# Sparse-attention plus tensor-train FFN block: a sixth qs slot, bias rows prepared inside the main loop, split residual reload, bound arguments in the P·V matmuls

A Trainium2 kernel in raw Bass for eight cores, reviewed for correctness before it was run.

## The reference

~~~python
import numpy as np
import jax
import jax.numpy as jnp
def _softmax(x, axis=-1):
    return jax.nn.softmax(x, axis=axis)
def _gelu(x):
    return jax.nn.gelu(x, approximate=True)
def _silu(x):
    return jax.nn.silu(x)
def _sigmoid(x):
    return jax.nn.sigmoid(x)
def _layernorm(x, axis=-1, eps=1e-5):
    m = jnp.mean(x, axis=axis, keepdims=True)
    v = jnp.var(x, axis=axis, keepdims=True)
    return (x - m) / jnp.sqrt(v + eps)
def _scatter_add(tgt, idx, src, axis=0):
    return tgt.at[idx].add(src)
def _segment_sum(src, seg, n):
    return jax.ops.segment_sum(src, seg, n)
kernel_name = 'mk_sandwich_d1_jaxref_1024_6fd208'
def setup_inputs(seed: int = 0):
    np.random.seed(seed)
    _w = jnp.asarray
    def _L0_attn_setup():
        import jax, jax.numpy as jnp
        import numpy as np
        _DENSE_LOCAL_W = 32
        _DYADIC = [48, 64, 96, 128, 192, 256, 384, 512, 768, 1024, 1536]
        OFFSETS = sorted(set(range(_DENSE_LOCAL_W + 1)) | set(_DYADIC))
        B, N, D, H = (2, 4096, 1024, 16)
        HD = D // H
        NEG = -1e+30
        def _shift(t, o):
            if o == 0:
                return t
            n = t.shape[2]
            return jnp.pad(t, ((0, 0), (0, 0), (o, 0), (0, 0)))[:, :, :n]
        key = jax.random.key(seed)
        ks = jax.random.split(key, 9)
        alphas = jnp.linspace(0.2, 2.0, H)
        delta = jnp.log1p(jnp.asarray(OFFSETS, dtype=jnp.float32))
        pos_bias = -delta[:, None] * alphas[None, :]
        return {'x': jax.random.normal(ks[0], (B, N, D), jnp.float32), 'qkv_w': jax.random.normal(ks[1], (3 * D, D), jnp.float32) * 0.02, 'qkv_b': jax.random.normal(ks[2], (3 * D,), jnp.float32) * 0.01, 'out_w': jax.random.normal(ks[3], (D, D), jnp.float32) * 0.02, 'out_b': jnp.zeros((D,), jnp.float32), 'gate_w': jax.random.normal(ks[4], (D, D), jnp.float32) * 0.02, 'gate_b': jnp.zeros((D,), jnp.float32), 'pos_bias': pos_bias, 'scale_embed': jax.random.normal(ks[5], (len(OFFSETS), HD), jnp.float32) * 0.02, 'if_gain': 1.0 + jax.random.normal(ks[6], (H,), jnp.float32) * 0.05}
    _L0_attn_in = _L0_attn_setup()
    def _L0_ffn_setup():
        import jax, jax.numpy as jnp
        import numpy as np
        OUT_FEATURES = 512
        IN_FEATURES = 512
        def _unfold_tt(G1, G2):
            W = jnp.einsum('abcd,cefg->abefdg', G1, G2)
            return W.reshape(OUT_FEATURES, IN_FEATURES)
        key = jax.random.key(seed)
        ks = jax.random.split(key, 5)
        std = np.sqrt(2.0 / IN_FEATURES).astype(np.float32)
        x = jax.random.normal(ks[0], (8, 4096, 2 * IN_FEATURES), dtype=jnp.float32)
        G1_R = jax.random.uniform(ks[1], (1, 32, 4, 32), jnp.float32, -std, std)
        G2_R = jax.random.uniform(ks[2], (4, 16, 1, 16), jnp.float32, -std, std)
        G1_I = jax.random.uniform(ks[3], (1, 32, 4, 32), jnp.float32, -std, std)
        G2_I = jax.random.uniform(ks[4], (4, 16, 1, 16), jnp.float32, -std, std)
        bias_real = jnp.zeros((OUT_FEATURES,), jnp.float32)
        bias_imag = jnp.zeros((OUT_FEATURES,), jnp.float32)
        return {'x': x, 'G1_R': G1_R, 'G2_R': G2_R, 'G1_I': G1_I, 'G2_I': G2_I, 'bias_real': bias_real, 'bias_imag': bias_imag}
    _L0_ffn_in = _L0_ffn_setup()
    _d = {
        "L0_attn_x": _L0_attn_in["x"],
        "L0_attn_qkv_w": _L0_attn_in["qkv_w"],
        "L0_attn_qkv_b": _L0_attn_in["qkv_b"],
        "L0_attn_out_w": _L0_attn_in["out_w"],
        "L0_attn_out_b": _L0_attn_in["out_b"],
        "L0_attn_gate_w": _L0_attn_in["gate_w"],
        "L0_attn_gate_b": _L0_attn_in["gate_b"],
        "L0_attn_pos_bias": _L0_attn_in["pos_bias"],
        "L0_attn_scale_embed": _L0_attn_in["scale_embed"],
        "L0_attn_if_gain": _L0_attn_in["if_gain"],
        "L0_ffn_G1_R": _L0_ffn_in["G1_R"],
        "L0_ffn_G2_R": _L0_ffn_in["G2_R"],
        "L0_ffn_G1_I": _L0_ffn_in["G1_I"],
        "L0_ffn_G2_I": _L0_ffn_in["G2_I"],
        "L0_ffn_bias_real": _L0_ffn_in["bias_real"],
        "L0_ffn_bias_imag": _L0_ffn_in["bias_imag"],
    }
    _x0 = _d["L0_attn_x"]
    _d["L0_attn_x"] = jax.random.normal(jax.random.fold_in(jax.random.key(seed), 1), (2, 8192, 1024), dtype=_x0.dtype)
    del _x0
    return _d
def reference(L0_attn_x, L0_attn_qkv_w, L0_attn_qkv_b, L0_attn_out_w, L0_attn_out_b, L0_attn_gate_w, L0_attn_gate_b, L0_attn_pos_bias, L0_attn_scale_embed, L0_attn_if_gain, L0_ffn_G1_R, L0_ffn_G2_R, L0_ffn_G1_I, L0_ffn_G2_I, L0_ffn_bias_real, L0_ffn_bias_imag):
    def _L0_attn_ref(x, qkv_w, qkv_b, out_w, out_b, gate_w, gate_b, pos_bias, scale_embed, if_gain):
        import jax, jax.numpy as jnp
        import numpy as np
        _DENSE_LOCAL_W = 32
        _DYADIC = [48, 64, 96, 128, 192, 256, 384, 512, 768, 1024, 1536]
        OFFSETS = sorted(set(range(_DENSE_LOCAL_W + 1)) | set(_DYADIC))
        B, N, D, H = (2, 4096, 1024, 16)
        HD = D // H
        NEG = -1e+30
        def _shift(t, o):
            if o == 0:
                return t
            n = t.shape[2]
            return jnp.pad(t, ((0, 0), (0, 0), (o, 0), (0, 0)))[:, :, :n]
        b, n, d = x.shape
        qkv = x @ qkv_w.T + qkv_b
        q, k, v = jnp.split(qkv, 3, axis=-1)
        heads = lambda t: t.reshape(b, n, H, HD).transpose(0, 2, 1, 3)
        q, k, v = (heads(q), heads(k), heads(v))
        inv = 1.0 / jnp.sqrt(jnp.asarray(HD, x.dtype))
        qs = jnp.einsum('bhnd,od->bhno', q, scale_embed)
        pos = jnp.arange(n)
        logits = []
        for i, o in enumerate(OFFSETS):
            qk = jnp.einsum('bhnd,bhnd->bhn', q, _shift(k, o))
            lg = qk * inv * (1.0 + qs[..., i]) + pos_bias[i][None, :, None]
            lg = jnp.where(pos[None, None, :] >= o, lg, NEG)
            logits.append(lg)
        logits = jnp.stack(logits, axis=-1)
        p = jax.nn.softmax(logits, axis=-1)
        out = jnp.zeros_like(q)
        for i, o in enumerate(OFFSETS):
            out = out + p[..., i][..., None] * _shift(v, o)
        out = out * if_gain[None, :, None, None]
        out_flat = out.transpose(0, 2, 1, 3).reshape(b, n, d)
        gate = jax.nn.sigmoid(x @ gate_w.T + gate_b)
        return out_flat * gate @ out_w.T + out_b
    def _L0_ffn_ref(x, G1_R, G2_R, G1_I, G2_I, bias_real, bias_imag):
        import jax, jax.numpy as jnp
        import numpy as np
        OUT_FEATURES = 512
        IN_FEATURES = 512
        def _unfold_tt(G1, G2):
            W = jnp.einsum('abcd,cefg->abefdg', G1, G2)
            return W.reshape(OUT_FEATURES, IN_FEATURES)
        W_real = _unfold_tt(G1_R, G2_R)
        W_imag = _unfold_tt(G1_I, G2_I)
        x_real, x_imag = jnp.split(x, 2, axis=-1)
        out_real = x_real @ W_real.T - x_imag @ W_imag.T + bias_real
        out_imag = x_real @ W_imag.T + x_imag @ W_real.T + bias_imag
        return jnp.concatenate([out_real, out_imag], axis=-1)
    x = L0_attn_x
    x = x + _layernorm(_L0_attn_ref(_layernorm(x, axis=-1), L0_attn_qkv_w, L0_attn_qkv_b, L0_attn_out_w, L0_attn_out_b, L0_attn_gate_w, L0_attn_gate_b, L0_attn_pos_bias, L0_attn_scale_embed, L0_attn_if_gain), axis=-1)
    x = x + _layernorm(_L0_ffn_ref(_layernorm(x, axis=-1), L0_ffn_G1_R, L0_ffn_G2_R, L0_ffn_G1_I, L0_ffn_G2_I, L0_ffn_bias_real, L0_ffn_bias_imag), axis=-1)
    return x
~~~

## The kernel before

This version failed with a data race:

~~~text
RaceCondition: Single-core race (core 0)
READ(rw1) without proper synchronization with prior op WRITE(rw1) which is Activation instruction #269, but this READ is only synchronized with Activation instructions through #263.
Prior Instruction I-8077 : ACT TensorCopy out=[dt.float16@rw1_set+5888:[[8192, 128], [44, 2], [88, 8], [1, 44]]] in=[dt.float32@ps_set+3072:[[4096, 128], [512, 2], [1, 352]]]  update:S[s_scalar]++1
Current Instruction I-6715 : DVE TensorScalarPtr out=[dt.float32@rx_set:[[3072, 128], [44, 16], [1, 33]]] in=[dt.float16@rw1_set+5888:[[8192, 128], [44, 16], [1, 33]], 1, dt.float16@rw1_set+16:[[8192, 128], [49, 16], [1, 33]]] op0=AluOpType.add reverse0=False op1=AluOpType.mult reverse1=False apply_transpose=False is_tensor_scalar_addr=False is_scalar_tensor_tensor=True is_tensor_tensor_scan=False negate_second_output=False  update:S[s_vector]++1
~~~

~~~python
import contextlib
from collections import defaultdict
import numpy as np
import concourse.bass as bass
import concourse.mybir as mybir
from concourse.bass_utils import run_bass_kernel_spmd
F32 = mybir.dt.float32
F16 = mybir.dt.float16
AF = mybir.ActivationFunctionType
ALU = mybir.AluOpType
AX = mybir.AxisListType
B, N, D, H, HD = 2, 8192, 1024, 16, 64
TOK, HALO, TOT = 2048, 1536, 3584
NG = TOT // 512
NQ = TOK // 128
NU = 16
DENSE = list(range(33))
DYAD = [48, 64, 96, 128, 192, 256, 384, 512, 768, 1024, 1536]
OIDX = {o: i for i, o in enumerate(DENSE + DYAD)}
SLOT_OFF = [32 - s for s in range(33)] + [48] + \
           [256, 192, 128, 64] + [1536, 1024, 512] + [384, 96] + [768]
NS = len(SLOT_OFF)
CGROUPS = [(34, 4, 40, 2), (38, 3, 0, 16), (41, 2, 36, 9), (43, 1, 24, 1)]
LRUN, CRUN = 49, 47
WK = 112
ROW = H * WK
SKEW = ROW + 1
IMG = 2048
IMGSKEW = IMG + 16
UNIT = 128 * IMGSKEW
IMGSIZE = 16 * UNIT + 48 * IMG
NEG = -30000.0
ENGINES = ("sync", "tensor", "vector", "scalar", "gpsimd")
class Queues:
    def __init__(self):
        self.q = {e: [] for e in ENGINES}
        self.count = defaultdict(int)
    def op(self, eng, fn, *waits, done=True):
        tok = None
        if done:
            self.count[eng] += 1
            tok = (eng, self.count[eng])
        self.q[eng].append((fn, waits, tok, 1))
        return tok
    def dma(self, eng, slot, out, in_, *waits):
        self.count[slot] += 16
        tok = (slot, self.count[slot])
        self.q[eng].append((lambda e: e.dma_start(out=out, in_=in_), waits, tok, 16))
        return tok
    def emit(self, nc, stack):
        sems = {s: stack.enter_context(nc.semaphore("s_" + s)) for s in self.count}
        with nc.Block() as block:
            for eng in ENGINES:
                def body(e, ops=self.q[eng]):
                    seen = {}
                    for fn, waits, tok, amount in ops:
                        for w in waits:
                            if w is not None and seen.get(w[0], 0) < w[1]:
                                e.wait_ge(sems[w[0]], w[1])
                                seen[w[0]] = w[1]
                        if fn is None:
                            continue
                        ins = fn(e)
                        if tok is not None:
                            ins.then_inc(sems[tok[0]], amount)
                on_engine(block, eng)(body)
def on_engine(block, eng):
    return {"sync": block.sync, "tensor": block.tensor, "vector": block.vector,
            "scalar": block.scalar, "gpsimd": block.gpsimd}[eng]
def sv(h, off, *dims, p0=0, np_=128):
    pitch = h.shape[1]
    return bass.AP(h, p0 * pitch + off, [[pitch, np_]] + [list(d) for d in dims])
def build_program():
    nc = bass.Bass("TRN2", target_bir_lowering=False)
    t = {}
    def din(name, shape, dtype=F32):
        t[name] = nc.dram_tensor(name, shape, dtype, kind="ExternalInput")
    def dint(name, shape, dtype=F16):
        t[name] = nc.dram_tensor(name, shape, dtype, kind="Internal")
    din("xs", [TOT, D])
    for w in ("wk", "wq", "wg"):
        din(w, [4, 128, 2048])
    din("wv", [2, 128, 4096])
    din("wo", [128, 8192])
    din("kbc", [128, 8]); din("qbc", [128, 8]); din("gbc", [128, 8]); din("vbc", [128, 8])
    din("ifg", [128, 8])
    din("ob2", [2, D]); din("fb2", [2, D]); din("rowsel", [2, 1])
    din("se2", [128, NS]); din("ident", [128, 128])
    din("pbm", [NU, 128, H * NS], F16)
    din("g1", [2, 4, 128, 128]); din("g2", [2, 128, 64])
    t["out"] = nc.dram_tensor("out", [TOK, D], F32, kind="ExternalOutput")
    dint("vimg", [TOT * D])
    dint("simg", [NQ * 128 * SKEW + 64])
    dint("cimg", [NU * 128 * ROW + 64])
    dint("plimg", [IMGSIZE])
    dint("pcimg", [IMGSIZE])
    dint("wbimg", [128 * 8192])
    es = contextlib.ExitStack()
    qs_ = Queues()
    op, dma = qs_.op, qs_.dma
    def sb(name, cols, dtype=F16):
        return es.enter_context(nc.sbuf_tensor(name, [128, cols], dtype))
    rk = sb("rk", 8 * TOT)
    rq = sb("rq", 8 * TOK)
    ry = sb("ry", 5 * 4096)
    rw0, rw1, rw2 = sb("rw0", 8192), sb("rw1", 8192), sb("rw2", 8192)
    rx = sb("rx", 3 * 1024, F32)
    rt = sb("rt", 2 * 1024)
    rv = sb("rv", 2 * 1024)
    rs = sb("rs", 2 * ROW)
    idb = sb("idb", 128)
    seb = sb("seb", NS)
    sel = sb("sel", 128)
    cst = sb("cst", 48, F32)
    stt_ = sb("stt", 96, F32)
    smx = sb("smx", 48, F32)
    ps = es.enter_context(nc.psum_tensor("ps", [128, 4096], F32))
    ph = ps.bitcast(F16)
    kbc, qbc, gbc, vbc, hifg = (cst[:, 8 * i:8 * i + 8] for i in range(5))
    epsc = cst[:, 40:41]
    bank = [None] * 8
    zt = rq
    z0 = op("gpsimd", lambda e: e.memset(zt[:, 0:4096], 0.0))
    op("vector", lambda e: e.memset(epsc, 1e-5))
    cl = []
    for i, nm in enumerate(("kbc", "qbc", "gbc", "vbc", "ifg")):
        cl.append(dma("scalar", "cl", cst[:, 8 * i:8 * i + 8], t[nm].ap()))
    idf = sv(rx, 2048, [1, 128])
    sef = sv(rx, 2048 + 128, [1, NS])
    dma("scalar", "cl", idf, t["ident"].ap())
    cl = dma("scalar", "cl", sef, t["se2"].ap())
    cid = op("vector", lambda e: e.tensor_copy(idb[:], idf), cl)
    cse = op("vector", lambda e: e.tensor_scalar(seb[:], sef, 8.0, None, ALU.mult), cl)
    op("vector", lambda e: e.tensor_scalar(qbc, qbc, 0.125, None, ALU.mult), cl)
    op("vector", lambda e: e.tensor_scalar(gbc, gbc, 0.5, None, ALU.mult), cl)
    cc = op("vector", lambda e: e.tensor_scalar(hifg, hifg, 0.5, None, ALU.mult), cl)
    wkt, wvt, wqt = {}, {}, {}
    for c in range(4):
        wkt[c] = dma("gpsimd", f"wk{c}", rw0[:, c * 2048:(c + 1) * 2048], t["wk"].ap()[c])
    for c in range(2):
        wvt[c] = dma("gpsimd", f"wv{c}", rw2[:, c * 4096:(c + 1) * 4096], t["wv"].ap()[c])
    for c in range(4):
        wqt[c] = dma("gpsimd", f"wq{c}", rw1[:, c * 2048:(c + 1) * 2048], t["wq"].ap()[c])
    zl = None
    for name in ("plimg", "pcimg"):
        o = 0
        while o < IMGSIZE:
            n = min(128 * 4096, IMGSIZE - o) // 128
            zl = dma("gpsimd", "zero", bass.AP(t[name], o, [[n, 128], [1, n]]), zt[:, 0:n], z0)
            o += 128 * n
    WB = 4 * 4096
    ryf = ry.bitcast(F32)
    acc, tmp, g1s = (sv(ryf, WB // 2 + o, [1, 512]) for o in (0, 512, 1024))
    accw = sv(ryf, WB // 2, [16, 32], [1, 16])
    tmpw = sv(ryf, WB // 2 + 512, [16, 32], [1, 16])
    w16 = [sv(ry, WB + 3072 + i * 512, [1, 512]) for i in range(2)]
    g2t = dma("gpsimd", "g2", stt_[:, 32:96], t["g2"].ap()[0])
    tk, w16free, wi = None, [None, None], 0
    wbt = []
    for ri in range(2):
        if ri == 1:
            g2t = dma("gpsimd", "g2", stt_[:, 32:96], t["g2"].ap()[1], tk)
        g1t = dma("gpsimd", "g1", sv(ryf, WB // 2 + 1024, [128, 4], [1, 128]),
                  bass.AP(t["g1"], ri * 4 * 128 * 128, [[128, 128], [128 * 128, 4], [1, 128]]), tk)
        for ic in range(4):
            for c in range(4):
                a = sv(ryf, WB // 2 + 1024 + ic * 128 + c * 32, [1, 32], [0, 16])
                b = sv(stt_, 32 + c * 16, [0, 32], [1, 16])
                dst = accw if c == 0 else tmpw
                tk = op("gpsimd", lambda e, o_=dst, a_=a, b_=b: e.tensor_tensor(o_, a_, b_, ALU.mult),
                        g1t, g2t, tk)
                if c:
                    tk = op("gpsimd", lambda e: e.tensor_tensor(acc, acc, tmp, ALU.add), tk)
            outs = [(1.0, [(ic, 0), (4 + ic, 1)])] if ri == 0 else \
                   [(1.0, [(ic, 1)]), (-1.0, [(4 + ic, 0)])]
            last = tk
            for sign, places in outs:
                s = wi % 2
                wi += 1
                c16 = op("gpsimd", lambda e, o_=w16[s], g=sign: e.tensor_scalar(o_, acc, g, 0.0, ALU.mult, ALU.add),
                         last, w16free[s])
                for icg, oh in places:
                    w16free[s] = dma("gpsimd", f"wb{s}",
                                     bass.AP(t["wbimg"], icg * 1024 + oh * 512, [[8192, 128], [1, 512]]),
                                     w16[s], c16)
                tk = c16
    wbt = list(w16free)
    scratch_free = wbt
    xtok, xfree, y1t_tok, y1t_free = {}, [cse, cse, cse], {}, [None, None]
    y1tok, y1free = {}, [None] * 4
    trfree = [None]
    def x_load(tt):
        if tt < NG * 4:
            xtok[tt] = dma("sync", f"x{tt % 3}", rx[:, (tt % 3) * 1024:(tt % 3 + 1) * 1024],
                           bass.AP(t["xs"], tt * 128 * D, [[D, 128], [1, D]]), xfree[tt % 3])
    def stats(src0, src1, base, *waits):
        st = [stt_[:, base:base + 6], stt_[:, base + 6:base + 12]]
        op("vector", lambda e: e.bn_stats(st[0], src0), *waits, done=False)
        b1 = op("vector", lambda e: e.bn_stats(st[1], src1))
        a = op("vector", lambda e: e.bn_aggr(stt_[:, base + 12:base + 14], stt_[:, base:base + 12]), b1)
        return a
    def ln_1(tt):
        x = rx[:, (tt % 3) * 1024:(tt % 3 + 1) * 1024]
        base = (tt % 2) * 16
        a = stats(x[:, 0:512], x[:, 512:1024], base, xtok[tt])
        return op("scalar", lambda e: e.activation(stt_[:, base + 14:base + 15], stt_[:, base + 13:base + 14],
                                                   AF.Sqrt, bias=epsc), a)
    def ln_2(tt, sq):
        x = rx[:, (tt % 3) * 1024:(tt % 3 + 1) * 1024]
        y = rt[:, (tt % 2) * 1024:(tt % 2 + 1) * 1024]
        base = (tt % 2) * 16
        rstd, nmr, mean = (stt_[:, base + k:base + k + 1] for k in (14, 15, 12))
        r = op("vector", lambda e: e.reciprocal(rstd, rstd), sq)
        m = op("vector", lambda e: e.tensor_scalar(nmr, mean, rstd, -1.0, ALU.mult, ALU.mult), r)
        n = op("scalar", lambda e: e.activation(y, x, AF.Identity, bias=nmr, scale=rstd), m, y1t_free[tt % 2])
        y1t_tok[tt] = n
        xfree[tt % 3] = n
        x_load(tt + 3)
    def ln_3(tt):
        g = tt // 4
        y = rt[:, (tt % 2) * 1024:(tt % 2 + 1) * 1024]
        for c in range(8):
            tp = op("tensor", lambda e, c=c: e.transpose(ph[:, 3 * 1024 + c * 128:3 * 1024 + (c + 1) * 128],
                                                         y[:, c * 128:(c + 1) * 128], idb[:]),
                    y1t_tok[tt], trfree[0], cid, done=(c == 7))
        y1t_free[tt % 2] = tp
        dst = sv(ry, (g % 4) * 4096 + (tt % 4) * 128, [512, 8], [1, 128])
        src = sv(ph, 3 * 1024, [128, 8], [1, 128])
        trfree[0] = op("vector", lambda e: e.tensor_copy(dst, src), tp, y1free[g % 4])
        y1tok[tt] = trfree[0]
    pjn = [0]
    kev, qev = {}, {}
    vst = [None, None]
    vtok = {}
    def pj_bank():
        b = pjn[0] % 3
        pjn[0] += 1
        return b
    def fm_chunk(w, wt, g, oc, evict, slot=None):
        b = pj_bank()
        sl = g % 4 if slot is None else slot
        for ic in range(8):
            wof = (oc // 2) * 2048 + ic * 256 + (oc % 2) * 128
            mm = op("tensor", lambda e, ic=ic, wof=wof: e.matmul(
                ps[:, b * 512:(b + 1) * 512], w[:, wof:wof + 128],
                ry[:, sl * 4096 + ic * 512:sl * 4096 + (ic + 1) * 512], start=(ic == 0), stop=(ic == 7)),
                wt[oc // 2], bank[b], *(y1tok[4 * g + j] for j in range(4)), done=(ic == 7))
        bank[b] = evict(ps[:, b * 512:(b + 1) * 512], mm)
        return mm
    def k_chunk(g, oc):
        def ev(src, mm):
            kev[g, oc] = op("scalar", lambda e: e.activation(
                rk[:, oc * TOT + g * 512:oc * TOT + (g + 1) * 512], src, AF.Identity, bias=kbc[:, oc:oc + 1]), mm, cc)
            return kev[g, oc]
        return fm_chunk(rw0, wkt, g, oc, ev)
    def q_chunk(g, oc):
        def ev(src, mm):
            qev[g, oc] = op("scalar", lambda e: e.activation(
                rq[:, oc * TOK + (g - 3) * 512:oc * TOK + (g - 2) * 512], src, AF.Identity,
                bias=qbc[:, oc:oc + 1], scale=0.125), mm, cc, zl)
            return qev[g, oc]
        return fm_chunk(rw1, wqt, g, oc, ev)
    def v_chunk(tt, half, eng):
        g, s = tt // 4, tt % 2
        b = pj_bank()
        src = ps[:, b * 512:(b + 1) * 512]
        for ic in range(8):
            yo = (g % 4) * 4096 + ic * 512 + (tt % 4) * 128
            mm = op("tensor", lambda e, ic=ic, yo=yo: e.matmul(
                src, ry[:, yo:yo + 128], rw2[:, half * 4096 + ic * 512:half * 4096 + (ic + 1) * 512],
                start=(ic == 0), stop=(ic == 7)), wvt[half], bank[b], y1tok[tt], done=(ic == 7))
        dst = rv[:, s * 1024 + half * 512:s * 1024 + (half + 1) * 512]
        if eng == "scalar":
            bank[b] = op("scalar", lambda e: e.copy(dst, src), mm, vst[s])
        else:
            bank[b] = op("vector", lambda e: e.tensor_copy(dst, src), mm, vst[s])
        vtok[tt, half] = bank[b]
        if half == 1:
            vst[s] = dma("sync", f"v{s}", bass.AP(t["vimg"], tt * 128 * D, [[D, 128], [1, D]]),
                         rv[:, s * 1024:(s + 1) * 1024], vtok[tt, 0], vtok[tt, 1])
            vdone[tt] = vst[s]
        return mm
    vdone = {}
    qkn, rsn = [0], [0]
    rsfree = [None, None]
    sdone, cdone = {}, {}
    rstok = {}
    def qk_pair():
        b = 4 + 2 * (qkn[0] % 2)
        qkn[0] += 1
        return b
    def evict(eng, dst, src, *waits):
        if eng == "scalar":
            return op("scalar", lambda e: e.copy(dst, src), *waits)
        return op("vector", lambda e: e.tensor_copy(dst, src), *waits)
    def s_chunk(b, slot, c8, eng, mm):
        dst = sv(rs, slot * ROW + c8 * 8 * WK, [WK, 2], [2 * WK, 4], [1, WK])
        src = sv(ps, b * 512, [512, 2], [WK, 4], [1, WK])
        bank[b] = bank[b + 1] = evict(eng, dst, src, mm, rsfree[slot])
        return bank[b]
    def local_chunk(qt, c8, eng):
        slot = (rsn[0] // 2) % 2
        rsn[0] += 1
        b = qk_pair()
        g = 3 + qt // 4
        n0 = qt * 128
        for hpl in range(4):
            hp = 4 * c8 + hpl
            for hb in range(2):
                for r in range(2):
                    mm = op("tensor", lambda e, hp=hp, hpl=hpl, hb=hb, r=r: e.matmul(
                        ps[hb * 64:(hb + 1) * 64, (b + r) * 512 + hpl * WK:(b + r) * 512 + (hpl + 1) * WK],
                        rq[r * 64:(r + 1) * 64, hp * TOK + n0 + hb * 64:hp * TOK + n0 + hb * 64 + 64],
                        rk[r * 64:(r + 1) * 64, hp * TOT + HALO + n0 + hb * 64 - 48:
                           hp * TOT + HALO + n0 + hb * 64 + 64],
                        start=True, stop=True, tile_position=(r * 64, hb * 64)),
                        bank[b], bank[b + 1], kev[g, hp], qev[g, hp], done=(hpl == 3 and hb == 1 and r == 1))
        rstok[c8] = s_chunk(b, slot, c8, eng, mm)
        if c8 == 1:
            for hb in range(2):
                rsfree[slot] = dma("sync", f"s{slot}",
                                   bass.AP(t["simg"], (qt * 128 + hb * 64) * SKEW, [[ROW, 64], [1, ROW]]),
                                   rs[hb * 64:(hb + 1) * 64, slot * ROW:(slot + 1) * ROW], rstok[0], rstok[1])
            sdone[qt] = rsfree[slot]
    for i in range(3):
        x_load(i)
    for tt in range(4):
        ln_2(tt, ln_1(tt))
        ln_3(tt)
    for g in range(NG):
        nxt, sq = {}, {}
        qk = [(qt, c8) for qt in range((g - 4) * 4, (g - 3) * 4) for c8 in range(2)] if g >= 4 else []
        for i in range(16):
            j, k = i // 4, i % 4
            if g + 1 < NG:
                tt = 4 * (g + 1) + j
                if k == 0:
                    sq[j] = ln_1(tt)
                elif k == 1:
                    ln_2(tt, sq[j])
                elif k == 3:
                    ln_3(tt)
            if i < 8:
                mm = k_chunk(g, i)
            elif g < 3:
                mm = v_chunk(4 * g + (i - 8) // 2, i % 2, "scalar")
            else:
                mm = q_chunk(g, i - 8)
            if i % 2 == 1 and qk:
                local_chunk(*qk.pop(0), "vector")
        if g < 3:
            y1free[g % 4] = mm
    lastk = mm
    for qt in range(12, 16):
        for c8 in range(2):
            local_chunk(qt, c8, "vector" if c8 == 0 else "scalar")
    wgt = {}
    for c in range(4):
        wgt[c] = dma("gpsimd", f"wg{c}", rw0[:, c * 2048:(c + 1) * 2048], t["wg"].ap()[c], lastk)
    LB = [rw1[:, i * 784:(i + 1) * 784] for i in range(2)]
    CB = [rw1[:, 1568 + i * 752:1568 + (i + 1) * 752] for i in range(2)]
    PM = [rw1[:, 3072 + i * 704:3072 + (i + 1) * 704] for i in range(2)]
    PP = [rw1[:, 4480 + i * 704:4480 + (i + 1) * 704] for i in range(2)]
    QS = [rw1[:, 5888 + i * 704:5888 + (i + 1) * 704] for i in range(3)] + \
         [rt[:, i * 704:(i + 1) * 704] for i in range(2)]
    TB = [rx[:, i * 704:(i + 1) * 704] for i in range(2)]
    TH = [rx[:, 1408 + i * 512:1408 + (i + 1) * 512] for i in range(2)]
    NQS = len(QS)
    qsfree = [lastk] * NQS
    qstok = {}
    s1done, pdone, scat = {}, {}, {}
    gath = {}
    def coarse_qk(u, c8):
        slot = (rsn[0] // 2) % 2
        rsn[0] += 1
        b = qk_pair()
        for hpl in range(4):
            hp = 4 * c8 + hpl
            for k in range(2):
                for r in range(2):
                    mm = op("tensor", lambda e, hp=hp, hpl=hpl, k=k, r=r: e.matmul(
                        ps[k * 64:(k + 1) * 64, (b + r) * 512 + hpl * WK:(b + r) * 512 + (hpl + 1) * WK],
                        sv(rq, hp * TOK + 2 * u + k, [32, 64], p0=r * 64, np_=64),
                        sv(rk, hp * TOT + 2 * u + k, [32, WK], p0=r * 64, np_=64),
                        start=True, stop=True, tile_position=(r * 64, k * 64)),
                        bank[b], bank[b + 1], kev[6, 7], qev[6, 7], done=(hpl == 3 and k == 1 and r == 1))
        rstok[c8] = s_chunk(b, slot, c8, "scalar", mm)
        if c8 == 1:
            rsfree[slot] = dma("sync", f"s{slot}", bass.AP(t["cimg"], u * 128 * ROW, [[ROW, 128], [1, ROW]]),
                               rs[:, slot * ROW:(slot + 1) * ROW], rstok[0], rstok[1])
            cdone[u] = rsfree[slot]
        return mm
    def coarse_qs(u):
        b = qk_pair()
        for hp in range(8):
            for k in range(2):
                for r in range(2):
                    mm = op("tensor", lambda e, hp=hp, k=k, r=r: e.matmul(
                        ps[k * 64:(k + 1) * 64, (b + r) * 512 + hp * NS:(b + r) * 512 + (hp + 1) * NS],
                        sv(rq, hp * TOK + 2 * u + k, [32, 64], p0=r * 64, np_=64),
                        seb[r * 64:(r + 1) * 64, :], start=True, stop=True, tile_position=(r * 64, k * 64)),
                        bank[b], bank[b + 1], cse, done=(hp == 7 and k == 1 and r == 1))
        s = u % NQS
        dst = sv(QS[s].tensor, QS[s].offset, [NS, 2], [2 * NS, 8], [1, NS])
        src = sv(ps, b * 512, [512, 2], [NS, 8], [1, NS])
        bank[b] = bank[b + 1] = qstok[u] = evict("scalar", dst, src, mm, qsfree[s])
        return mm
    def gather(v):
        s = v % 2
        for k in range(2):
            gl = dma("sync", f"gl{s}",
                     sv(rw1, s * 784, [LRUN, 16], [1, LRUN], p0=k * 64, np_=64),
                     bass.AP(t["simg"], (2 * v + k) * SKEW, [[32 * SKEW, 64], [WK, 16], [1, LRUN]]),
                     *(sdone[q] for q in range(NQ)), s1done.get(v - 2), lastk)
        for k in range(2):
            gc = dma("sync", f"gc{s}",
                     sv(rw1, 1568 + s * 752, [CRUN, 16], [1, CRUN], p0=k * 64, np_=64),
                     bass.AP(t["cimg"], (2 * v + k) * 64 * ROW, [[SKEW, 64], [WK, 16], [1, CRUN]]),
                     cdone[v], s1done.get(v - 2))
        gp = dma("gpsimd", f"gp{s}", PM[s], t["pbm"].ap()[v], s1done.get(v - 2), lastk)
        gath[v] = (gl, gc, gp)
    mxd, Zd, rzd = (smx[:, 16 * i:16 * i + 16] for i in range(3))
    expt = {}
    def softmax(v):
        s = v % 2
        L, C, P_, T, Q = LB[s], CB[s], PP[s], TB[s], QS[v % NQS]
        T3 = T.rearrange("p (h s) -> p h s", h=16)
        gl, gc, gp = gath[v]
        def logits(slot0, n, src, first):
            o_ = sv(rx, T.offset + slot0, [NS, 16], [1, n])
            q_ = sv(Q.tensor, Q.offset + slot0, [NS, 16], [1, n])
            return op("vector", lambda e: e.scalar_tensor_tensor(o_, q_, 1.0, src, ALU.add, ALU.mult),
                      *first)
        w = (gl, gc, qstok[v], scat.get(v - 2), pdone.get(v - 2))
        logits(0, 33, sv(rw1, L.offset + 16, [LRUN, 16], [1, 33]), w)
        logits(33, 1, sv(rw1, L.offset, [LRUN, 16], [1, 1]), ())
        for s0, n, p0, st in CGROUPS:
            a = logits(s0, n, sv(rw1, C.offset + p0, [CRUN, 16], [st, n]), ())
        qsfree[v % NQS] = a
        s1done[v] = op("vector", lambda e: e.tensor_tensor(T, T, PM[s], ALU.add), a, gp)
        m = op("vector", lambda e: e.tensor_reduce(mxd, T3, AX.X, ALU.max), s1done[v])
        mb = sv(smx, 0, [1, 16], [0, NS])
        d = op("vector", lambda e: e.tensor_tensor(T3, T3, mb, ALU.subtract), m)
        x = op("scalar", lambda e: e.activation(T, T, AF.Exp), d)
        z = op("vector", lambda e: e.tensor_reduce(Zd, T3, AX.X, ALU.add), x)
        rz = op("vector", lambda e: e.reciprocal(rzd, Zd), z)
        po = P_.rearrange("p (s h) -> p s h", h=16)
        ti = sv(rx, T.offset, [1, NS], [NS, 16])
        rb = sv(smx, 32, [0, NS], [1, 16])
        pdone[v] = op("vector", lambda e: e.tensor_tensor(po, ti, rb, ALU.mult), rz, scat.get(v - 2))
    def scatter(v):
        P_ = PP[v % 2]
        sem = f"sc{v % 2}"
        for k in range(2):
            c = 2 * v + k
            dma("sync", sem, bass.AP(t["plimg"], c * IMGSKEW + 16 * IMG, [[32 * IMGSKEW, 64], [IMG, 33], [1, 16]]),
                P_[k * 64:(k + 1) * 64, 0:528].rearrange("p (s h) -> p s h", h=16), pdone[v], zl)
            dma("sync", sem, bass.AP(t["plimg"], c * IMGSKEW, [[32 * IMGSKEW, 64], [1, 16]]),
                P_[k * 64:(k + 1) * 64, 528:544])
        for s0, n, p0, st in CGROUPS:
            scat[v] = dma("sync", sem,
                          bass.AP(t["pcimg"], v * UNIT + p0 * IMG, [[IMGSKEW, 128], [st * IMG, n], [1, 16]]),
                          P_[:, s0 * 16:(s0 + n) * 16].rearrange("p (s h) -> p s h", h=16))
    CF = 0
    PB = [16384 + i * 2048 for i in range(6)]
    pvfree = [None] * 6
    pvn = [0]
    blk = {}
    def block_load(kind, idx, half, eng, *waits):
        s = pvn[0] % 6
        pvn[0] += 1
        base = idx * UNIT + half * 64 * IMGSKEW
        img = t["plimg"] if kind == "l" else t["pcimg"]
        li = dma(eng, f"bi{kind}{s}", sv(rk, PB[s], [1, 1024], np_=WK),
                 bass.AP(img, base, [[IMG, WK], [1, 1024]]), pvfree[s], *waits)
        if kind == "l":
            src = bass.AP(t["vimg"], (HALO + idx * 128 + half * 64 - 48) * D, [[D, WK], [1, D]])
        else:
            src = bass.AP(t["vimg"], (2 * idx + half) * D, [[32 * D, WK], [1, D]])
        lv = dma(eng, f"bv{kind}{s}", sv(rk, PB[s] + 1024, [1, 1024], np_=WK), src, pvfree[s],
                 *(vdone[tt] for tt in range(NG * 4)))
        blk[kind, idx, half] = (s, li, lv)
    def pv_blocks(kind, idx, b):
        for half in range(2):
            s, li, lv = blk[kind, idx, half]
            for hp in range(8):
                for r in range(2):
                    h = 2 * hp + r
                    mm = op("tensor", lambda e, h=h, hp=hp, r=r: e.matmul(
                        ps[r * 64:(r + 1) * 64, b * 512 + hp * 128 + half * 64:b * 512 + hp * 128 + half * 64 + 64],
                        sv(rk, PB[s] + 1024 + h * 64, [1, 64], np_=WK),
                        sv(rk, PB[s] + h, [16, 64], np_=WK),
                        start=True, stop=True, tile_position=(0, r * 64)),
                        li, lv, bank[b], bank[b + 1], done=(hp == 7 and r == 1))
            pvfree[s] = mm
        return mm
    cpart = {}
    def class_pv(u):
        b = qk_pair()
        mm = pv_blocks("c", u, b)
        src = sv(ps, b * 512, [128, 8], [1, 128])
        dst = sv(rk, CF + u * 128, [TOK, 8], [1, 128])
        bv = sv(cst, 24, [1, 8], [0, 128])
        cpart[u] = bank[b] = bank[b + 1] = op(
            "vector", lambda e: e.tensor_tensor(dst, src, bv, ALU.add), mm, lastqk)
    gslot = {3: 4, 4: 3, 5: 0, 6: 1}
    gtok, thfree, gn = {}, [None, None], [0]
    def g_chunk(g, oc):
        s = gn[0] % 2
        gn[0] += 1
        def ev(src, mm):
            th = op("scalar", lambda e: e.activation(TH[s], src, AF.Tanh, bias=gbc[:, oc:oc + 1], scale=0.5),
                    mm, thfree[s])
            dst = ry[:, gslot[g] * 4096 + oc * 512:gslot[g] * 4096 + (oc + 1) * 512]
            gtok[g, oc] = thfree[s] = op("gpsimd", lambda e: e.tensor_scalar(
                dst, TH[s], hifg[:, oc:oc + 1], hifg[:, oc:oc + 1], ALU.mult, ALU.add), th, gfree[gslot[g]], *wbt)
            return th
        return fm_chunk(rw0, wgt, g, oc, ev)
    gfree = {3: None, 4: None, 0: None, 1: None}
    smslot = {}
    for v in range(NU):
        smslot.setdefault(int(2.5 + 1.25 * v), []).append(v)
    NB = 32
    lastqk = None
    wbl = wol = None
    wbig, wo_ = rw2, rq
    for s in range(NB):
        if s < 16:
            v_chunk(12 + s, 0, "scalar")
            coarse_qk(s, 0)
            coarse_qk(s, 1)
            mm = v_chunk(12 + s, 1, "scalar")
            lastqk = coarse_qs(s)
            if s == 15:
                wbl = dma("gpsimd", "wbl", wbig[:], bass.AP(t["wbimg"], 0, [[8192, 128], [1, 8192]]), mm, *wbt)
                wol = dma("gpsimd", "wol", wo_[:, 0:8192], t["wo"].ap(), lastqk)
        else:
            w = s - 16
            g, o0 = 3 + w // 4, (w % 4) * 2
            if w == 0:
                for i in range(6):
                    pvfree[i] = lastqk
                for u in range(2):
                    for half in range(2):
                        block_load("c", u, half, "gpsimd", scat[u])
            if w + 2 < NU:
                for half in range(2):
                    block_load("c", w + 2, half, "gpsimd", scat[w + 2])
            g_chunk(g, o0)
            class_pv(w)
            mm = g_chunk(g, o0 + 1)
            if w % 4 == 3:
                gfree[{3: 3, 4: 0, 5: 1, 6: 2}[g]] = mm
        for v in smslot.get(s + 1, ()):
            gather(v)
        for v in smslot.get(s, ()):
            softmax(v)
            scatter(v)
    lastg = mm
    obr, fbr = rs[:, 0:1024], rs[:, 1024:2048]
    bsf = sv(rx, 0, [1, 1024], np_=2)
    ones_ready = op("vector", lambda e: e.memset(rs[:, 0:2048], 0.0), rsfree[0], rsfree[1])
    op("vector", lambda e: e.memset(sel[:], 0.0), done=False)
    op("vector", lambda e: e.memset(sel[0:2, :], 1.0), done=False)
    rsl = dma("scalar", "rsl", cst[0:2, 41:42], t["rowsel"].ap())
    smlast = pdone[NU - 1]
    brt = ones_ready
    for nm, row in (("ob2", 0), ("fb2", 1024)):
        ld = dma("scalar", "brl", bsf, t[nm].ap(), brt, smlast, lastg)
        hi = sv(rv, 0, [1, 1024], np_=2)
        lo = sv(rx, 1024, [1, 1024], np_=2)
        a = op("vector", lambda e: e.tensor_copy(hi, bsf), ld, vst[0], vst[1])
        a = op("vector", lambda e: e.tensor_tensor(lo, bsf, hi, ALU.subtract), a)
        a = op("vector", lambda e: e.tensor_tensor(bsf, hi, lo, ALU.subtract), a)
        dst = sv(rs, row, [1, 1024], np_=2)
        brt = op("vector", lambda e, d_=dst: e.scalar_tensor_tensor(
            d_, bsf, cst[0:2, 41:42], lo, ALU.mult, ALU.add), a, rsl)
    rqf = rq.bitcast(F32)
    XS = [rqf[:, 4096 + i * 1024:4096 + (i + 1) * 1024] for i in range(4)]
    FO = [rx[:, i * 1024:(i + 1) * 1024] for i in range(2)]
    AT = [rw1[:, i * 1024:(i + 1) * 1024] for i in range(2)]
    GA = [rw1[:, (2 + i) * 1024:(3 + i) * 1024] for i in range(2)]
    X2 = [rw1[:, (4 + i) * 1024:(5 + i) * 1024] for i in range(2)]
    XT = [rw1[:, (6 + i) * 1024:(7 + i) * 1024] for i in range(2)]
    xsl, xsfree = {}, [lastqk] * 4
    odone = []
    pvm, gat, opm, x1t, c1t, x2t, x2f, ffm, aggt, xtt = ({} for _ in range(10))
    def sc(i, n=1):
        return stt_[:, i:i + n]
    def d_load(tt):
        if tt < NQ:
            for half in range(2):
                block_load("l", tt, half, "sync", *(scat[v] for v in range(NU)))
            xsl[tt] = dma("sync", f"xs{tt % 4}", XS[tt % 4],
                          bass.AP(t["xs"], (HALO + tt * 128) * D, [[D, 128], [1, D]]), xsfree[tt % 4])
    def d_pv(tt):
        pvm[tt] = pv_blocks("l", tt, 4)
    def d_merge(tt):
        src = sv(ps, 4 * 512, [128, 8], [32, 4], [1, 32])
        cin = sv(rk, CF + 4 * tt, [TOK, 8], [1, 4], [64, 32])
        at = AT[tt % 2].rearrange("p (a i c) -> p a i c", a=8, i=4)
        a = op("vector", lambda e: e.tensor_tensor(at, src, cin, ALU.add), pvm[tt], cpart[NU - 1], smlast)
        bank[4] = bank[5] = a
        g = 3 + tt // 4
        gsrc = sv(ry, gslot[g] * 4096 + (tt % 4) * 128, [512, 8], [1, 128])
        a2 = AT[tt % 2].rearrange("p (a n) -> p a n", a=8)
        go = GA[tt % 2].rearrange("p (a n) -> p a n", a=8)
        gat[tt] = op("vector", lambda e: e.tensor_tensor(go, a2, gsrc, ALU.mult), a, gtok[g, 7], opm.get(tt - 2))
    def proj(src, w, wrow, b, *waits):
        for half in range(2):
            dst = ps[:, (b + half) * 512:(b + half + 1) * 512]
            op("tensor", lambda e, d_=dst, half=half: e.matmul(
                d_, sel[:], wrow[:, half * 512:(half + 1) * 512], start=True, stop=False),
                bank[b], bank[b + 1], brt, *waits, done=False)
            for ic in range(8):
                mm = op("tensor", lambda e, d_=dst, ic=ic, half=half: e.matmul(
                    d_, src[:, ic * 128:(ic + 1) * 128], w[:, ic * 1024 + half * 512:ic * 1024 + (half + 1) * 512],
                    start=False, stop=(ic == 7)), done=(half == 1 and ic == 7))
        return mm
    def d_op(tt):
        opm[tt] = proj(GA[tt % 2], wo_, obr, 0, gat[tt], wol)
    def d_ln(tt):
        X = XS[tt % 4]
        base = 0
        a = stats(ps[:, 0:512], ps[:, 512:1024], 0, opm[tt])
        q = op("scalar", lambda e: e.activation(sc(14), sc(13), AF.Sqrt, bias=epsc), a)
        r = op("vector", lambda e: e.reciprocal(sc(14), sc(14)), q)
        c1 = sc(80 + tt % 4)
        op("vector", lambda e: e.tensor_tensor(c1, sc(12), sc(14), ALU.mult), r, done=False)
        x1t[tt] = op("vector", lambda e: e.scalar_tensor_tensor(
            X, ps[:, 0:1024], sc(14), X, ALU.mult, ALU.add), r, xsl[tt])
        bank[0] = bank[1] = x1t[tt]
        a = stats(X[:, 0:512], X[:, 512:1024], 16, x1t[tt])
        q = op("scalar", lambda e: e.activation(sc(30), sc(29), AF.Sqrt, bias=epsc), a)
        r = op("vector", lambda e: e.reciprocal(sc(30), sc(30)), q)
        m = op("vector", lambda e: e.tensor_scalar(sc(31), sc(28), sc(30), -1.0, ALU.mult, ALU.mult), r)
        x2t[tt] = op("scalar", lambda e: e.activation(X2[tt % 2], X, AF.Identity, bias=sc(31), scale=sc(30)),
                     m, x2f.get(tt - 2))
    def d_tr(tt):
        for c in range(8):
            tp = op("tensor", lambda e, c=c: e.transpose(ph[:, 3 * 1024 + c * 128:3 * 1024 + (c + 1) * 128],
                                                         X2[tt % 2][:, c * 128:(c + 1) * 128], idb[:]),
                    x2t[tt], trfree[0], done=(c == 7))
        x2f[tt] = tp
        trfree[0] = xtt[tt] = op("scalar", lambda e: e.copy(XT[tt % 2], ph[:, 3072:4096]), tp, ffm.get(tt - 2))
    def d_ffn(tt):
        ffm[tt] = proj(XT[tt % 2], wbig, fbr, 6, xtt[tt], wbl)
    def d_fin1(tt):
        a = stats(ps[:, 3072:3584], ps[:, 3584:4096], 32, ffm[tt])
        aggt[tt] = op("scalar", lambda e: e.activation(sc(46), sc(45), AF.Sqrt, bias=epsc), a)
    def d_fin2(tt):
        r = op("vector", lambda e: e.reciprocal(sc(46), sc(46)), aggt[tt])
        m = op("vector", lambda e: e.scalar_tensor_tensor(
            sc(47), sc(44), sc(46), sc(80 + tt % 4), ALU.mult, ALU.add), r)
        m = op("vector", lambda e: e.tensor_scalar(sc(47), sc(47), -1.0, None, ALU.mult), m)
        fo = FO[tt % 2]
        f = op("scalar", lambda e: e.activation(fo, ps[:, 3072:4096], AF.Identity, bias=sc(47), scale=sc(46)),
               m, fofree[tt % 2])
        bank[6] = bank[7] = f
        fot[tt] = f
    fofree, fot = [brt, brt], {}
    def d_out(tt):
        X = XS[tt % 4]
        a = op("vector", lambda e: e.tensor_tensor(X, X, FO[tt % 2], ALU.add), fot[tt], x2t[tt])
        fofree[tt % 2] = a
        xsfree[tt % 4] = dma("sync", f"o{tt % 4}", bass.AP(t["out"], tt * 128 * D, [[D, 128], [1, D]]), X, a)
        odone.append(xsfree[tt % 4])
    d_load(0)
    d_load(1)
    d_load(2)
    for s in range(NQ + 4):
        if s - 3 >= 0 and s - 3 < NQ:
            d_fin1(s - 3)
        if s < NQ:
            d_pv(s)
            d_merge(s)
        if 0 <= s - 3 < NQ:
            d_fin2(s - 3)
        if 0 <= s - 1 < NQ:
            d_op(s - 1)
        if 0 <= s - 2 < NQ:
            d_tr(s - 2)
            d_ffn(s - 2)
        if 0 <= s - 3 < NQ:
            d_out(s - 3)
        if 0 <= s - 1 < NQ:
            d_ln(s - 1)
        d_load(s + 3)
    op("sync", None, *odone[-4:], done=False)
    with nc.allow_non_contiguous_dma(reason="skewed rows"):
        qs_.emit(nc, es)
    es.close()
    return nc
def _g1(g1):
    g1 = np.asarray(g1, np.float32).reshape(32, 4, 32)
    p = np.arange(128)
    out = np.empty((4, 128, 4, 32), np.float32)
    for c in range(4):
        for ic in range(4):
            out[ic, :, c, :] = g1[:, c, ic * 8 + p // 16].T
    return out.reshape(4, 128, 128)
def _g2(g2):
    g2 = np.asarray(g2, np.float32).reshape(4, 16, 16)
    p = np.arange(128)
    out = np.empty((128, 4, 16), np.float32)
    for c in range(4):
        out[:, c, :] = g2[c, :, p % 16]
    return out.reshape(128, 64)
def _wchunks(wT, n):
    w = wT.reshape(8, 128, n, 1024 // n)
    return np.ascontiguousarray(w.transpose(2, 1, 0, 3).reshape(n, 128, 8192 // n))
def _cols(v):
    return np.ascontiguousarray(np.asarray(v, np.float32).reshape(8, 128).T)
def _build_inputs(ins):
    x = np.asarray(ins["L0_attn_x"], np.float32)
    qkv = np.asarray(ins["L0_attn_qkv_w"], np.float32)
    qkvb = np.asarray(ins["L0_attn_qkv_b"], np.float32)
    se = np.asarray(ins["L0_attn_scale_embed"], np.float32)
    pb = np.asarray(ins["L0_attn_pos_bias"], np.float32)
    sidx = [OIDX[o] for o in SLOT_OFF]
    seT = np.ascontiguousarray(se[sidx].T)
    fb = np.concatenate([np.asarray(ins["L0_ffn_bias_real"], np.float32),
                         np.asarray(ins["L0_ffn_bias_imag"], np.float32)])
    ob = np.asarray(ins["L0_attn_out_b"], np.float32)
    woT = np.asarray(ins["L0_attn_out_w"], np.float32).T
    common = dict(
        wq=_wchunks(qkv[0:1024].T, 4), wk=_wchunks(qkv[1024:2048].T, 4),
        wv=_wchunks(qkv[2048:3072].T, 2), wg=_wchunks(np.asarray(ins["L0_attn_gate_w"], np.float32).T, 4),
        wo=np.ascontiguousarray(woT.reshape(8, 128, 1024).transpose(1, 0, 2).reshape(128, 8192)),
        qbc=_cols(qkvb[0:1024]), kbc=_cols(qkvb[1024:2048]), vbc=_cols(qkvb[2048:3072]),
        gbc=_cols(ins["L0_attn_gate_b"]),
        ifg=_cols(np.repeat(np.asarray(ins["L0_attn_if_gain"], np.float32), HD)),
        ob2=np.stack([ob, ob]), fb2=np.stack([fb, fb]), rowsel=np.array([[1.0], [0.0]], np.float32),
        se2=np.concatenate([seT, seT], axis=0), ident=np.eye(128, dtype=np.float32),
        g1=np.stack([_g1(ins["L0_ffn_G1_R"]), _g1(ins["L0_ffn_G1_I"])]),
        g2=np.stack([_g2(ins["L0_ffn_G2_R"]), _g2(ins["L0_ffn_G2_I"])]),
    )
    tok = (32 * np.arange(64)[None, None, :] + 2 * np.arange(NU)[:, None, None]
           + np.arange(2)[None, :, None]).reshape(NU, 128)
    in_maps = []
    for core in range(8):
        b, qq = core // 4, core % 4
        s0 = qq * TOK
        xs = np.zeros((TOT, D), np.float32)
        src = x[b, max(s0 - HALO, 0): s0 + TOK]
        xs[TOT - src.shape[0]:] = src
        pbm = np.empty((NU, 128, H, NS), np.float32)
        for s, o in enumerate(SLOT_OFF):
            ok = (s0 + tok) >= o
            pbm[:, :, :, s] = np.where(ok[:, :, None], pb[OIDX[o]][None, None, :], NEG)
        in_maps.append(dict(common, xs=xs, pbm=pbm.reshape(NU, 128, H * NS).astype(np.float16)))
    return in_maps
_prog_cache = {}
def kernel(**inputs):
    in_maps = _build_inputs(inputs)
    if "nc" not in _prog_cache:
        _prog_cache["nc"] = build_program()
    nc = _prog_cache["nc"]
    res = run_bass_kernel_spmd(nc, in_maps, core_ids=list(range(8)))
    out = np.empty((B, N, D), np.float32)
    for core in range(8):
        b, qq = core // 4, core % 4
        out[b, qq * TOK:(qq + 1) * TOK] = res.results[core]["out"]
    return out
~~~

## The change

The kernel runs one transformer block over eight cores. Local and strided scores go through skewed DRAM images, softmax runs per residue class, P·V reads scattered probability images, and a last phase does gate, output projection, layernorms and FFN.
This version gives the per-unit qs buffer a sixth slot, in the unused tail of `rx`, so that an eviction never lands on a slot whose softmax is still to come. It moves bias-row preparation to step 24 of the main loop, using the free upper half of `rq` as scratch.
It also separates the residual reload `x_again` from the block loads, so each reload follows the store that frees its buffer. `s` and `half` are bound in the `pv_blocks` lambda because the instructions are emitted later.

~~~diff
--- before.py
+++ after.py
@@ -190,9 +190,9 @@
     y1tok, y1free = {}, [None] * 4
     trfree = [None]
     def x_load(tt):
         if tt < NG * 4:
-            xtok[tt] = dma("sync", f"x{tt % 3}", rx[:, (tt % 3) * 1024:(tt % 3 + 1) * 1024],
+            xtok[tt] = dma("sync", f"xa{tt % 3}", rx[:, (tt % 3) * 1024:(tt % 3 + 1) * 1024],
                            bass.AP(t["xs"], tt * 128 * D, [[D, 128], [1, D]]), xfree[tt % 3])
     def stats(src0, src1, base, *waits):
         st = [stt_[:, base:base + 6], stt_[:, base + 6:base + 12]]
         op("vector", lambda e: e.bn_stats(st[0], src0), *waits, done=False)
@@ -361,9 +361,9 @@
     CB = [rw1[:, 1568 + i * 752:1568 + (i + 1) * 752] for i in range(2)]
     PM = [rw1[:, 3072 + i * 704:3072 + (i + 1) * 704] for i in range(2)]
     PP = [rw1[:, 4480 + i * 704:4480 + (i + 1) * 704] for i in range(2)]
     QS = [rw1[:, 5888 + i * 704:5888 + (i + 1) * 704] for i in range(3)] + \
-         [rt[:, i * 704:(i + 1) * 704] for i in range(2)]
+         [rt[:, i * 704:(i + 1) * 704] for i in range(2)] + [rx.bitcast(F16)[:, 4864:4864 + 704]]
     TB = [rx[:, i * 704:(i + 1) * 704] for i in range(2)]
     TH = [rx[:, 1408 + i * 512:1408 + (i + 1) * 512] for i in range(2)]
     NQS = len(QS)
     qsfree = [lastk] * NQS
@@ -485,9 +485,9 @@
             s, li, lv = blk[kind, idx, half]
             for hp in range(8):
                 for r in range(2):
                     h = 2 * hp + r
-                    mm = op("tensor", lambda e, h=h, hp=hp, r=r: e.matmul(
+                    mm = op("tensor", lambda e, h=h, hp=hp, r=r, s=s, half=half: e.matmul(
                         ps[r * 64:(r + 1) * 64, b * 512 + hp * 128 + half * 64:b * 512 + hp * 128 + half * 64 + 64],
                         sv(rk, PB[s] + 1024 + h * 64, [1, 64], np_=WK),
                         sv(rk, PB[s] + h, [16, 64], np_=WK),
                         start=True, stop=True, tile_position=(0, r * 64)),
@@ -515,8 +515,27 @@
             gtok[g, oc] = thfree[s] = op("gpsimd", lambda e: e.tensor_scalar(
                 dst, TH[s], hifg[:, oc:oc + 1], hifg[:, oc:oc + 1], ALU.mult, ALU.add), th, gfree[gslot[g]], *wbt)
             return th
         return fm_chunk(rw0, wgt, g, oc, ev)
+    rqf = rq.bitcast(F32)
+    XS = [rqf[:, 4096 + i * 1024:4096 + (i + 1) * 1024] for i in range(4)]
+    obr, fbr = rs[:, 0:1024], rs[:, 1024:2048]
+    brt = []
+    def bias_rows():
+        bsf, lo = XS[0][0:2, :], XS[1][0:2, :]
+        hi = rv[0:2, 0:1024]
+        z = op("vector", lambda e: e.memset(rs[:, 0:2048], 0.0), rsfree[0], rsfree[1])
+        s0 = op("vector", lambda e: e.memset(sel[:], 0.0))
+        op("vector", lambda e: e.memset(sel[0:2, :], 1.0), s0, done=False)
+        rsl = dma("sync", "rsl", cst[0:2, 41:42], t["rowsel"].ap())
+        for nm, dst in (("ob2", obr[0:2, :]), ("fb2", fbr[0:2, :])):
+            ld = dma("sync", "brl", bsf, t[nm].ap(), z, lastqk)
+            a = op("vector", lambda e: e.tensor_copy(hi, bsf), ld, vst[0], vst[1])
+            a = op("vector", lambda e: e.tensor_tensor(lo, bsf, hi, ALU.subtract), a)
+            a = op("vector", lambda e: e.tensor_tensor(bsf, hi, lo, ALU.subtract), a)
+            z = op("vector", lambda e, d_=dst: e.scalar_tensor_tensor(
+                d_, bsf, cst[0:2, 41:42], lo, ALU.mult, ALU.add), a, rsl)
+        brt.append(z)
     gfree = {3: None, 4: None, 0: None, 1: None}
     smslot = {}
     for v in range(NU):
         smslot.setdefault(int(2.5 + 1.25 * v), []).append(v)
@@ -555,43 +574,27 @@
             gather(v)
         for v in smslot.get(s, ()):
             softmax(v)
             scatter(v)
-    lastg = mm
-    obr, fbr = rs[:, 0:1024], rs[:, 1024:2048]
-    bsf = sv(rx, 0, [1, 1024], np_=2)
-    ones_ready = op("vector", lambda e: e.memset(rs[:, 0:2048], 0.0), rsfree[0], rsfree[1])
-    op("vector", lambda e: e.memset(sel[:], 0.0), done=False)
-    op("vector", lambda e: e.memset(sel[0:2, :], 1.0), done=False)
-    rsl = dma("scalar", "rsl", cst[0:2, 41:42], t["rowsel"].ap())
+        if s == 24:
+            bias_rows()
     smlast = pdone[NU - 1]
-    brt = ones_ready
-    for nm, row in (("ob2", 0), ("fb2", 1024)):
-        ld = dma("scalar", "brl", bsf, t[nm].ap(), brt, smlast, lastg)
-        hi = sv(rv, 0, [1, 1024], np_=2)
-        lo = sv(rx, 1024, [1, 1024], np_=2)
-        a = op("vector", lambda e: e.tensor_copy(hi, bsf), ld, vst[0], vst[1])
-        a = op("vector", lambda e: e.tensor_tensor(lo, bsf, hi, ALU.subtract), a)
-        a = op("vector", lambda e: e.tensor_tensor(bsf, hi, lo, ALU.subtract), a)
-        dst = sv(rs, row, [1, 1024], np_=2)
-        brt = op("vector", lambda e, d_=dst: e.scalar_tensor_tensor(
-            d_, bsf, cst[0:2, 41:42], lo, ALU.mult, ALU.add), a, rsl)
-    rqf = rq.bitcast(F32)
-    XS = [rqf[:, 4096 + i * 1024:4096 + (i + 1) * 1024] for i in range(4)]
     FO = [rx[:, i * 1024:(i + 1) * 1024] for i in range(2)]
     AT = [rw1[:, i * 1024:(i + 1) * 1024] for i in range(2)]
     GA = [rw1[:, (2 + i) * 1024:(3 + i) * 1024] for i in range(2)]
     X2 = [rw1[:, (4 + i) * 1024:(5 + i) * 1024] for i in range(2)]
     XT = [rw1[:, (6 + i) * 1024:(7 + i) * 1024] for i in range(2)]
-    xsl, xsfree = {}, [lastqk] * 4
+    xsl, xsfree = {}, [brt[0]] * 4
     odone = []
     pvm, gat, opm, x1t, c1t, x2t, x2f, ffm, aggt, xtt = ({} for _ in range(10))
     def sc(i, n=1):
         return stt_[:, i:i + n]
     def d_load(tt):
         if tt < NQ:
             for half in range(2):
                 block_load("l", tt, half, "sync", *(scat[v] for v in range(NU)))
+    def x_again(tt):
+        if tt < NQ:
             xsl[tt] = dma("sync", f"xs{tt % 4}", XS[tt % 4],
                           bass.AP(t["xs"], (HALO + tt * 128) * D, [[D, 128], [1, D]]), xsfree[tt % 4])
     def d_pv(tt):
         pvm[tt] = pv_blocks("l", tt, 4)
@@ -610,9 +613,9 @@
         for half in range(2):
             dst = ps[:, (b + half) * 512:(b + half + 1) * 512]
             op("tensor", lambda e, d_=dst, half=half: e.matmul(
                 d_, sel[:], wrow[:, half * 512:(half + 1) * 512], start=True, stop=False),
-                bank[b], bank[b + 1], brt, *waits, done=False)
+                bank[b], bank[b + 1], brt[0], *waits, done=False)
             for ic in range(8):
                 mm = op("tensor", lambda e, d_=dst, ic=ic, half=half: e.matmul(
                     d_, src[:, ic * 128:(ic + 1) * 128], w[:, ic * 1024 + half * 512:ic * 1024 + (half + 1) * 512],
                     start=False, stop=(ic == 7)), done=(half == 1 and ic == 7))
@@ -657,9 +660,9 @@
         f = op("scalar", lambda e: e.activation(fo, ps[:, 3072:4096], AF.Identity, bias=sc(47), scale=sc(46)),
                m, fofree[tt % 2])
         bank[6] = bank[7] = f
         fot[tt] = f
-    fofree, fot = [brt, brt], {}
+    fofree, fot = [gtok[6, 7]] * 2, {}
     def d_out(tt):
         X = XS[tt % 4]
         a = op("vector", lambda e: e.tensor_tensor(X, X, FO[tt % 2], ALU.add), fot[tt], x2t[tt])
         fofree[tt % 2] = a
@@ -667,8 +670,10 @@
         odone.append(xsfree[tt % 4])
     d_load(0)
     d_load(1)
     d_load(2)
+    for tt in range(4):
+        x_again(tt)
     for s in range(NQ + 4):
         if s - 3 >= 0 and s - 3 < NQ:
             d_fin1(s - 3)
         if s < NQ:
@@ -685,8 +690,10 @@
             d_out(s - 3)
         if 0 <= s - 1 < NQ:
             d_ln(s - 1)
         d_load(s + 3)
+        if s >= 3:
+            x_again(s + 1)
     op("sync", None, *odone[-4:], done=False)
     with nc.allow_non_contiguous_dma(reason="skewed rows"):
         qs_.emit(nc, es)
     es.close()
~~~

## The check

The check is the build for the chip, then a run in the instruction-level simulator with its race detector on. The run must end, and the outputs must be finite and agree with the reference within bounds. The ways it can end:

A. it passes
B. a data race: two accesses to the same memory (SBUF, PSUM or DRAM) that nothing orders, a PSUM bank conflict among them
C. a semaphore race: a wait that different increments can meet, or an increment or clear that is not ordered with a wait and can change what the wait sees
D. deadlock or hang: instructions wait on each other for ever, whether the build finds the cycle, the simulator stops, or the run times out
E. NaN or inf turns up in an output or on the way
F. wrong values: finite, but they differ from the reference by more than the check allows
G. a read of memory that was never written or still holds another tile's data, or an access out of bounds
H. the build refuses the kernel: no space, an operand or instruction that the hardware rules do not allow, or a check of the builder such as low-precision accumulation
I. the chip stops the program with an error

## The review, before the run

**The old race.** `coarse_qs(u)` is emitted at step u. `softmax(v)` is emitted at step `int(2.5 + 1.25 * v)`, after the step's chunk work. With five slots, u=15 reused slot 0 at step 15, before softmax(10) of that same step, so `qsfree` still held softmax(5). With six slots, u needs softmax(u-6) emitted in an earlier step:
- u=15 needs v=9, step 13.
- u=12 needs v=6, step 10.
- u=8 needs v=2, step 5.
- u=6 needs v=0, step 2.

Every case holds.

**Placement of the sixth slot.** fp16 columns 4864..5568 of `rx` are fp32 columns 2432..2784. `TB` ends at 1408 and `TH` ends at exactly 2432. `FO` later covers only 0..2048. The first write waits on `lastk`, which follows the last transposes and so every read of the x tiles. `sv` takes the pitch from the bitcast handle, as `sv(ph, ...)` already does.

**Late binding.** Lambdas run in `emit`. `s` and `half` change inside `pv_blocks` and are now defaults; `b` is a parameter. In the remaining lambdas, loop variables are defaults or locals of one call.

**bias_rows at step 24.**
- The last softmax is at step 21 and the last `coarse_qk` at 15, so `rs` is idle. The memset waits on both `rsfree` tokens.
- `XS[0]` and `XS[1]` are `rq` columns 8192..12288, clear of the `wol` target 0:8192. The load waits on `lastqk`.
- `hi` in `rv` waits on both `vst` tokens.
- The second `brl` load waits on the previous `z`, so that semaphore never has two loads in flight.
- Row 0 becomes hi-lo+lo and row 1 becomes lo, as intended.
- `xsfree = [brt[0]] * 4` orders the reloads after the scratch use.

**Residual buffers.** `x_again(s + 1)` runs at the end of step s, after `d_out(s - 3)` has replaced `xsfree[(s+1) % 4]`. Tiles 0..3 load up front, and `d_ln(tt)` at step tt+1 follows its load.

**FO.** `gtok[6, 7]` is the last gpsimd read of `TH`. `TB`'s last vector use precedes `m`, on which the activation waits.

**Deadlock.** Every wait names a token from an operation emitted earlier, so emission order is a valid execution order. A cycle is impossible.

**Block slots.** There are six. w=0 loads u=0,1,2. Each later load reuses a slot whose `pv_blocks` was emitted one step before. The local phase starts at counter 32 and refills after `d_pv(s)`.

**PSUM.** Output projection uses banks 0–1, transposes 3, local P·V 4–5, FFN 6–7. Each next writer waits on the eviction token. `proj` opens one group per bank.

**rw1 reuse.** `X2` overlaps `PP`, which the scatters read. The chain from all `scat` through `li`, `pvm` and the vector engine to the activation covers it.

**Indices.**
- Local: j = i+48-o; slots 0..32 sit at run offset 16+s, and 48 is at 0.
- Coarse: d = 48-o/32 matches all four `CGROUPS`.
- Images: row 129q+n'+d and column 16n'+h are unique, and the zero fill covers `IMGSIZE` exactly (8 × 524288 + 131072).
- `cin` index 64c+4tt+i matches the class layout.
- Omitting mean·rstd from X is harmless to the second layernorm; `sc(80 + tt % 4)` subtracts it at the end.

**Least trusted.** The class block loads on gpsimd wait only for `scat[idx]`, while scatter idx+1 on sync may still be writing `pcimg`. The half-1 load spans rows 129i+64..129i+175 in columns 1024 and up. Scatter i+1 reaches those columns only from row 129i+193. The bytes are disjoint, though the address ranges interleave. A detector comparing only bounding ranges would object. The class P·V and final phase are also unlikely to have been reached by the failed run.

A 0.77, B 0.09, C 0.01, D 0.01, E 0.02, F 0.06, G 0.01, H 0.02, I 0.01

Forecast: A.

## The result

The version passed the check. It also gave the right result on a Trainium2 chip.

## Why

The earlier run decides the main point. Its message names an activation-engine write to `rw1_set+5888`, which is slot 0 of `QS`, and a vector read of it together with `rw1_set+16`, which lies in `LB[0]`.

The trips can be counted out. Slot 0 of five belongs to units 0, 5, 10 and 15, and `LB[0]` to even `v`, so the reader is `softmax(0)` or `softmax(10)`. The write drains `ps_set+3072`, bank 6. `coarse_qs(u)` takes pair number 32+3u+2, which is odd, hence bank 6, for u=5 and u=15. `softmax(0)` precedes `coarse_qs(5)`, whose eviction waits for it, so the pair is `coarse_qs(15)` and `softmax(10)`.

The step numbers agree. `smslot.setdefault(int(2.5 + 1.25 * v), [])` puts `softmax(10)` in step 15, after `lastqk = coarse_qs(s)`. The eviction therefore waited on a `qsfree` last set by `softmax(5)`. A read ordered only by a semaphore for older data could meet unit 15's values in unit 10's slot.

With six slots, unit u follows unit u-6. `softmax(9)` is in step 13 and unit 15 in step 15, and the other pairs also have the softmax in an earlier step. `qsfree[s]` then holds the right token.

The place of the new slot is the next risk. `rx.bitcast(F16)[:, 4864:4864 + 704]` is fp32 columns 2432 to 2784, and `TH[1]` ends at 2432. `softmax(11)` reads slot 5 in step 16, after both `g_chunk` calls of that step. A slot starting a little lower would lie under a tanh output with nothing ordering the two (not run).

The change also repairs places further on that the stopped run does not show; two of them follow.

The `pv_blocks` lambdas run only in `emit`. Without `s=s, half=half`, both halves would use the final values: every matmul would take the second half's buffers and columns, and the first half's columns would not be written (not run).

The residual reload used to sit in `d_load(s + 3)`. The buffer of tile s+3 was last held by tile s-1, whose store is created by `d_out(s - 1)` in step s+2, so the wait named an older token. Now `x_again(s + 1)` in step s follows `d_out(s - 3)`, which has just set `xsfree[(s + 1) % 4]`. One step earlier would bring the stale token back (not run).

`bias_rows()` in step 24 writes `rs` after `rsfree[0], rsfree[1]`, and `rq` columns 8192 to 12288 after `lastqk`, clear of the `wol` target `wo_[:, 0:8192]`. `xsfree = {}, [brt[0]] * 4` in effect keeps the first residual loads off that scratch. The same call at the end of step 14 or earlier would disturb `rs` and `rq` while the coarse products still use them (not run).

`FO` overlays `TB` and `TH`. `fofree` names `gtok[6, 7]`, the last gpsimd read of `TH`, and `m` on the vector queue comes after the last read of `TB`.

Of the scatters, the class block loads name only `scat[idx]` in their waits. Half 1 reads rows 129i+64 to 129i+175 from column 1024 up, and scatter i+1 reaches those columns only from row 129i+193. The pass shows that the detector raised no objection there.

No run takes out one edit at a time, so the evidence does not say which edits were each needed. The rename of `x` to `xa` changes no wait. No error figures are shown, so the numeric margin is unknown.

## On a chip

The Trainium skill's page "PSUM — Partial Sum Buffer" says that matmuls from different row tiles into one bank and quadrant at the same time raise an error or give silently wrong sums, and nothing shown says whether the simulator models this. The code avoids it in the qk products by sending row tile `r` to bank `b + r`. The correct result on the chip closes it for the run made; other timings are not shown.

## The review in hindsight

The forecast was right. The step that decided it was the slot table: "u=15 reused slot 0 at step 15, before softmax(10) of that same step, so `qsfree` still held softmax(5)". The review rebuilt the old failure from emission order and then checked the six-slot distance. Placing the slot exactly at the end of `TH`, and tying `x_again(s + 1)` to the `d_out(s - 3)` before it, closed the two next risks.

The place named as least trusted was worked out in bytes, and the answer held. One small gap: it treated scatter idx+1 but not idx-1. That one is closed by code, because the gpsimd queue has already waited for `scat[idx-1]` before an earlier class load, and by rows and columns too. It also did not separate the units. For idx up to 12, `softmax(idx+3)` waits for `scat[idx+1]`, and its exp precedes scalar work that the gpsimd queue has waited for, directly or through the tensor engine, before the load. For idx 13 and 14 there is no such softmax, and the load is issued seven steps after the scatter in emission order, which alone orders nothing, so there the byte argument is the one that counts.

## What to carry to other kernels

When a ring of buffers is guarded by a token held in a Python list, check at the line that reads the list whether the previous user's release has already been emitted; if not, the wait names an older release and orders nothing useful. Compute the distance between the two for every unit when their schedules run at different rates, as here with one unit a step against one softmax every 1.25 steps. When a race stops a run early, read the stages after it as untested code: look for lambdas run later that capture loop variables, and for reloads placed ahead of the store that frees their buffer.
